# A change to a kernel

A Trainium2 kernel in raw Bass. Each change is traced through the code before it is run; then its result is given, and at the end why.

## The inputs

From the reference program:

~~~python
kernel_name = 'mk_xattn_ffn_d1_seqx_r2_7a6f9c'
~~~

The reference program's inputs, by name, type and shape:

~~~text
x: float32 [8, 1024, 512]
ctx_2048: float32 [8, 1601, 1024]
mask_BxS2_if0: int32 [8, 1601]
L0_xattn_W_in: float32 [512, 512]
L0_xattn_b_in: float32 [512]
L0_xattn_g_res: float32 [512]
L0_xattn_g_init: float32 [1024]
L0_ffn_Wq: float32 [512, 512]
L0_ffn_Wk: float32 [512, 512]
L0_ffn_Wv: float32 [512, 512]
L0_ffn_Wqa: float32 [512, 64]
L0_ffn_Wqb: float32 [64, 512]
L0_ffn_Wka: float32 [512, 64]
L0_ffn_Wkb: float32 [64, 512]
L0_ffn_Wg1a: float32 [512, 16]
L0_ffn_Wg1b: float32 [16, 512]
L0_ffn_bg1: float32 [512]
L0_ffn_Wg2a: float32 [512, 16]
L0_ffn_Wg2b: float32 [16, 512]
L0_ffn_bg2: float32 [512]
L0_ffn_We: float32 [512, 4]
L0_ffn_Wga: float32 [512, 64]
L0_ffn_Wgb: float32 [64, 512]
L0_ffn_norm_w: float32 [64]
L0_ffn_Wo: float32 [512, 512]
~~~

## The kernel

This version passes the check below. Parts that the changes do not touch are left out, as marked.

~~~python
import math
from contextlib import ExitStack
import concourse.bass as bass
from concourse import mybir
ALU = mybir.AluOpType
ACT = mybir.ActivationFunctionType
AX = mybir.AxisListType
F32 = mybir.dt.float32
BF16 = mybir.dt.bfloat16
I32 = mybir.dt.int32
LOOP_FROM, UNROLL = 4, 2
P = 128
D = 512
KC = D // P
H, DK = 8, 64
PAIRS = H // 2
NE = 4
SLOTS = 1 + NE
LORA, GLR = 64, 16
LN_EPS = 1e-5
RMS_EPS = 1e-5
NORMALIZER = 16.0
SCALE = DK ** -0.5
LOGP = -0.001
B_COEF = math.exp(LOGP)
SMALL = 5 + 5 + 5 + 2
LN_A = math.log(-math.expm1(LOGP))
def xattn_ffn(nc, x, ctx_in, lens, w_in, b_in, g_res, g_init, wq, wk, wv, wqa, wqb, wka, wkb,
              wg1a, wg1b, bg1, wg2a, wg2b, bg2, we, wga, wgb, norm_w, wo, out):
    B, S, _ = x.shape
    PLEN, DG = ctx_in.shape[1], ctx_in.shape[2]
    TB = S // P
    NT = B * TB
    LC = -(-PLEN // P)
    LCF = PLEN // P
    TAIL = PLEN - LCF * P
    NCOL = B * LC
# ... lines 38 to 41 left out
    with stack:
        def sb(name, shape, dt=F32):
            return stack.enter_context(nc.sbuf_tensor(name, shape, dt))
        def sem(name):
            return stack.enter_context(nc.semaphore(name))
        bank = [stack.enter_context(nc.psum_tensor(f"bank{i}", [P, D], F32)) for i in range(8)]
# ... lines 48 to 51 left out
        ones_b = sb("ones_b", [P, P], BF16)
        cum_mat = sb("cum_mat", [P, P])
        half_z = sb("half_z", [P, 2])
        sel_e = sb("sel_e", [NE, NE, P], BF16)
        rank = sb("rank", [P, NE])
        minus_half = sb("minus_half", [P, H])
        row_no = sb("row_no", [P, 1])
# ... lines 59 to 115 left out
        l_rank = sb("l_rank", [P, NE])
        l_best = sb("l_best", [P, 1])
        onehot = sb("onehot", [P, NE])
        fac = sb("fac", [P, 1])
        fac_q = sb("fac_q", [P, 1])
        onehot_t = sb("onehot_t", [NE, P], BF16)
        mask2 = sb("mask2", [P, 2, P])
        cum_mat2 = sb("cum_mat2", [P, P])
        z2_half = sb("z2_half", [P, 2, NE])
        mask_row = sb("mask_row", [P, NE, P])
        q1 = sb("q1", [P, D])
        k1 = sb("k1", [P, D])
        q2 = sb("q2", [P, D])
        v = sb("v", [P, 2, D])
        v_e = sb("v_e", [P, NE, D])
# ... lines 131 to 145 left out
        kt1 = sb("kt1", [P, 2, D])
        kt2 = sb("kt2", [P, 2, D])
        q1_t = sb("q1_t", [P, PAIRS, P])
        k1_t = sb("k1_t", [P, PAIRS, P])
        q2_t = sb("q2_t", [P, PAIRS, P])
        k2_t = sb("k2_t", [P, PAIRS, P])
        q2_te = sb("q2_te", [P, NE, PAIRS, P])
        att1 = sb("att1", [P, 2, PAIRS, P])
        att2 = sb("att2", [P, 2, PAIRS, P])
        state = sb("state", [P, PAIRS, SLOTS, DK])
        o = sb("o", [P, D])
        o_sq = sb("o_sq", [P, D])
        o_ss = sb("o_ss", [P, H])
        o_var = sb("o_var", [P, H])
# ... lines 160 to 162 left out
        res = sb("res", [P, 2, D])
        lens_i = lens_rows[0:NCOL, :]
        lens_i32 = lens_i
        lens_f = q2_te[0:NCOL, 0, 1, :]
        lens_t = q2_te[:, 0, 2, 0:NCOL]
        totals = q2_te[:, 0, 3, 0:NCOL].rearrange("p (b c) -> p b c", b=B)
        offs = q2_te[:, 1, 0, 0:NCOL].rearrange("p (b c) -> p b c", b=B)
        ends = q2_te[:, 1, 1, 0:NCOL].rearrange("p (b c) -> p b c", b=B)
        wrapped = q2_te[:, 1, 2, 0:NCOL]
        hi_no = q2_te[:, 1, 3, 0:NCOL]
        w_in_rows = ctx[:, :, :].rearrange("p a n -> p (a n)").rearrange("p (c n) -> p c n", c=KC)
        lo_no = q2_te[:, 2, 0, 0:NCOL]
        thr = q2_te[:, 2, 1, 0:TB + 1]
        col_no = q2_te[:, 2, 2, :]
        row_start = q2_te[:, 2, 3, 0:NT].rearrange("p (b t) -> p b t", b=B)
        before = q2_te[:, 3, 0, 0:NT].rearrange("p (b t) -> p b t", b=B)
        tile_tot = q2_te[:, 3, 1, 0:NT].rearrange("p (b t) -> p b t", b=B)
        row_first = q2_te[:, 3, 2, 0:NT].rearrange("p (b t) -> p b t", b=B)
        reached = v_e[:, 0:2, :].bitcast(BF16).rearrange("p a n -> p (a n)")[:, 0:NCOL * (TB + 1)]\
            .rearrange("p (c j) -> p c j", j=TB + 1)
        hi_hot = v_e[:, 2:4, :].bitcast(BF16).rearrange("p a n -> p (a n)")[:, 0:NCOL * TB]\
# ... lines 184 to 187 left out
        s = {n: sem(n) for n in """
# ... lines 189 to 195 left out
            q1_made k1_made v_made q1_copied k1_copied v_copied
            q2_made k2_made q2_copied k2_maxed k2_subbed k2_exped k2_summed k2_reced k2_faced
            g_normed sig_made silu_made
            hot_turned hot_t_made same_made same_used z2_made masks_made masks_copied
            gt1_made gt2_made dec_made gt1_exped gt2_exped dec_exped dec_kept
            qt1_made qt2_made k2d_made kt1_made kt2_made
            q1_turned k1_turned q2_turned k2_turned q1_t_made k1_t_made q2_t_made k2_t_made q2_te_made
            a1_made a2_made a1e_masked a1o_masked a2e_masked a2o_masked att_summed state_first o_made oe_copied o_copied o_sq_made kv0_made kv1_made kvd_made kv0_added kv1_added
            state_added state_made o_summed o_var_made o_rs_made o_gated_made o_n_made
            o_turned o_t_made y_made res_made
            """.split()}
# ... lines 207 to 214 left out
        def moved(eng, semaphores, tile, par):
            if not isinstance(tile, int) or tile >= 0:
                eng.wait_ge(semaphores[par], (tile - par) * 8 + 16)
        def at(eng, semaphore, tile):
            if isinstance(tile, int):
                if tile < 0:
                    return
                tile = min(tile, NT - 1)
            eng.wait_ge(semaphore, tile + 1)
        def heads(a):
            return a.rearrange("p (h d) -> p h d", h=H)
        def over_heads(col):
            return col.unsqueeze(2).to_broadcast([P, H, DK])
        def run(eng, step):
            for i in range(LOOP_FROM):
                step(i, i % UNROLL)
            with eng.Fori(LOOP_FROM, NT, UNROLL) as i:
                for u in range(UNROLL):
                    step(i + u, u)
            for i in range(NT, NT + 2):
                step(i, i % UNROLL)
        def live(tile):
            return not isinstance(tile, int) or 0 <= tile < NT
        block = stack.enter_context(nc.Block())
        @block.sync
        def _(sp):
            sp.wait_ge(s["consts_made"], 1)
            for b in range(B):
                sp.dma_start(lens_i[b * LCF:(b + 1) * LCF, :],
                             lens[b, 0:LCF * P].rearrange("(c k) -> c k", k=P)).then_inc(s["lens_in"], 16)
            sp.dma_start(lens_i[B * LCF:NCOL, 0:TAIL], lens[:, LCF * P:PLEN]).then_inc(s["lens_in"], 16)
            for dst, src in ((w_in_rows, w_in), (wq_s, wq), (wk_s, wk), (wv_s, wv), (wo_s, wo)):
                sp.dma_start(dst[:, :, :], src.rearrange("(c p) n -> p c n", p=P)).then_inc(s["weights_in"], 16)
            def load_x(t, par):
                at(sp, s["xb_made"], t - 2)
                at(sp, s["xhat_made"], t - 2)
                sp.dma_start(xs[:, par, :], x_rows[bass.ds(t * P, P), :]).then_inc(x_in[par], 16)
            def load_ctx(t, par):
                at(sp, s["dep_made"], t - 2)
                at(sp, s["ctx_sq"], t - 2)
                row = sp.value_load(first_row[0:1, bass.ds(t, 1)], min_val=0, max_val=B * PLEN - P)
                sp.dma_start(ctx[:, par, :], ctx_rows[bass.ds(row, P), :]).then_inc(ctx_loaded[par], 16)
            load_x(0, 0)
            sp.wait_ge(s["tables_ready"], 1)
            sp.wait_ge(s["w_in_turned"], 1)
            def step(i, u):
                if live(i):
                    load_ctx(i, u)
                if isinstance(i, int):
                    if i + 1 < NT:
                        load_x(i + 1, 1 - u)
                else:
                    load_x(i + 1, 1 - u)
                if live(i - 2):
                    at(sp, s["res_made"], i - 2)
                    sp.dma_start(out_rows[bass.ds((i - 2) * P, P), :], res[:, u, :]).then_inc(res_out[u], 16)
            for i in range(LOOP_FROM):
                step(i, i % 2)
            with sp.Fori(LOOP_FROM, NT - 2, 2) as i:
                for u in range(2):
                    step(i + u, u)
            for i in range(NT - 2, NT + 2):
                step(i, i % 2)
            for par in range(2):
                moved(sp, res_out, NT - 2 + par, par)
        @block.gpsimd
        def _(pool):
# ... lines 282 to 285 left out
            g.memset(ident[:, :], 0.0)
            g.memset(cum_mat[:, :], 0.0)
            g.memset(half_z[:, :], -1.0 / NORMALIZER)
            g.memset(sel_e[:, :, :], 0.0)
            g.memset(minus_half[:, :], -0.5)
            g.memset(last_row[:, :], 0.0)
            g.memset(bias_rows[:, :], 0.0)
# ... lines 293 to 308 left out
            def then(ins):
                nonlocal done
                done += 1
                ins.then_inc(s["consts_selected"], 1)
                pool.wait_ge(s["consts_selected"], done)
# ... lines 314 to 322 left out
                            fill=-1.0 / NORMALIZER, base=64, pattern=[[-1, P]], channel_multiplier=1))
            then(g.memset(half_z[64:P, 0:1], 0.0))
            then(g.memset(half_z[0:64, 1:2], 0.0))
            then(g.affine_select(out=sel_e[:, :, :], in_=sel_e[:, :, :], compare_op=ALU.not_equal, fill=1.0, base=0,
                            pattern=[[-1, NE], [0, P]], channel_multiplier=1))
            then(g.affine_select(out=last_row[:, :], in_=last_row[:, :], compare_op=ALU.not_equal, fill=1.0,
                            base=-(P - 1), pattern=[[0, 1]], channel_multiplier=1))
            then(g.affine_select(out=bias_rows[:, :], in_=bias_rows[:, :], compare_op=ALU.not_equal, fill=1.0,
# ... lines 331 to 368 left out
                    g.tensor_tensor(o_rs[:, :], o_var[:, :], minus_half[:, :], ALU.pow).then_inc(s["o_rs_made"], 1)
# ... lines 370 to 399 left out
        def _(act):
# ... lines 401 to 416 left out
            def step(i, u):
# ... lines 418 to 460 left out
                    at(act, s["silu_made"], b - 1)
                    sc.activation(sig[:, :], gate_l[:, 2, :], ACT.Exp, scale=-1.0).then_inc(s["sig_made"], 1)
                if live(c):
                    at(act, s["o_made"], c)
                    at(act, s["o_n_made"], c - 1)
                    oh = heads(o[:, :]).rearrange("p (a two) d -> p a two d", two=2)
                    sc.copy(oh[:, :, 0, :], bank[6][:, 0:PAIRS * DK].rearrange("p (a d) -> p a d", a=PAIRS)).then_inc(s["oe_copied"], 1)
                    sc.copy(oh[:, :, 1, :], bank[7][:, 0:PAIRS * DK].rearrange("p (a d) -> p a d", a=PAIRS)).then_inc(s["o_copied"], 1)
                    at(act, s["oe_copied"], c)
                    at(act, s["o_copied"], c)
                    at(act, s["o_summed"], c - 1)
                    sc.activation(o_sq[:, :], o[:, :], ACT.Square).then_inc(s["o_sq_made"], 1)
                if live(b):
                    at(act, s["gt1_made"], b)
                    at(act, s["q1_turned"], b - 1)
# ... lines 476 to 489 left out
                    for j in range(2):
                        last = sc.activation(dv[:, :, j, 1:SLOTS],
                                      bank[2][:, 8:8 + 2 * PAIRS * NE].rearrange("p (a j s) -> p a j s", a=PAIRS, j=2)[:, :, j, :],
                                      ACT.Exp)
                    last.then_inc(s["dec_exped"], 1)
                if live(a):
                    at(act, s["dep_made"], a)
                    at(act, s["dep_scaled"], a - 2)
                    sc.copy(depool[:, pa, :], bank[5][:, :]).then_inc(s["dep_copied"], 1)
                if live(b):
                    at(act, s["v_made"], b)
# ... lines 501 to 503 left out
                    for e in range(NE):
                        last = sc.mul(v_e[:, e, :], bank[3][:, :], onehot[:, e:e + 1])
                    last.then_inc(s["v_copied"], 1)
                    at(act, s["masks_made"], b)
                    at(act, s["q2_te_made"], b - 1)
                    sc.copy(mask_row[:, :, :], bank[4][:, :].rearrange("p (e t) -> p e t", e=NE)).then_inc(s["masks_copied"], 1)
                if live(c):
                    at(act, s["o_turned"], c)
                    at(act, s["y_made"], c - 1)
                    sc.copy(o_t[:, :, :], bank[6][:, :].rearrange("p (c t) -> p c t", c=KC)).then_inc(s["o_t_made"], 1)
                if live(b):
# ... lines 515 to 517 left out
                    at(act, s["k1_turned"], b)
                    sc.copy(k1_t[:, :, :], bank[4][:, :].rearrange("p (a t) -> p a t", a=PAIRS)).then_inc(s["k1_t_made"], 1)
                    at(act, s["q2_turned"], b)
                    at(act, s["q2_te_made"], b - 1)
                    sc.copy(q2_t[:, :, :], bank[5][:, :].rearrange("p (a t) -> p a t", a=PAIRS)).then_inc(s["q2_t_made"], 1)
                if live(a):
                    at(act, s["xn_turned"], a)
# ... lines 525 to 531 left out
        def _(pe):
            te = nc.tensor
            mm = te.matmul
            pe.wait_ge(s["consts_selected"], 13)
            pe.wait_ge(s["lens_float"], 1)
            te.transpose(bank[0][:, 0:NCOL], lens_f, ident[0:NCOL, 0:NCOL]).then_inc(s["lens_turned"], 1)
            pe.wait_ge(s["lens_turned"], 2)
            mm(bank[1][:, 0:NCOL], triu[:, :], lens_t, start=True, stop=True)
# ... lines 540 to 556 left out
            def rows(j):
                return slice(DK * j, DK * j + DK)
            def turn(bk, src):
                for k in range(KC):
                    last = te.transpose(bank[bk][:, k * P:(k + 1) * P], src[:, k * P:(k + 1) * P], ident[:, :])
                return last
            def product(bk, lhs_t, w):
                for k in range(KC):
                    last = mm(bank[bk][:, :], lhs_t[:, k, :], w[:, k, :], start=(k == 0), stop=(k == KC - 1))
                return last
            def step(i, u):
                a, b, c = i, i - 1, i - 2
                pa, pb, pc = u, 1 - u, u
                def attention(kt, qt, bk, made):
                    for pr in range(PAIRS):
                        for j in range(2):
                            last = mm(bank[bk + j][:, pr * P:(pr + 1) * P], kt[rows(j), pr, :], qt[rows(j), pr, :],
                                      start=True, stop=True)
                    last.then_inc(made, 1)
# ... lines 576 to 602 left out
                if live(b):
# ... lines 604 to 624 left out
                    mm(bank[1][:, :], low[96:96 + GLR + 1, P:2 * P], w_up[96:96 + GLR + 1, 1, :],
                       start=True, stop=True).then_inc(z_made[1], 1)
                if live(c):
                    at(pe, s["a2o_masked"], c)
                    at(pe, s["q1_copied"], c + 1)
                    at(pe, s["q2_te_made"], c)
                    at(pe, s["state_first"], c)
                    for pr in range(PAIRS):
                        for slot in range(SLOTS):
                            for j in range(2):
                                q = q1_t[rows(j), pr, :] if slot == 0 else q2_te[rows(j), slot - 1, pr, :]
                                mm(bank[6 + j][:, pr * DK:(pr + 1) * DK], q, state[rows(j), pr, slot, :],
                                   start=(slot == 0 and pr == 0), stop=False, skip_group_check=True)
                    pe.wait_ge(s["att_summed"], 2 * (c + 1))
                    for j in range(2):
                        for pr in range(PAIRS):
                            hd = slice((2 * pr + j) * DK, (2 * pr + j + 1) * DK)
                            last = mm(bank[6 + j][:, pr * DK:(pr + 1) * DK], att1[:, j, pr, :], v[:, pc, hd],
                                      start=False, stop=True, skip_group_check=True)
                    last.then_inc(s["o_made"], 1)
                    at(pe, s["q2_copied"], c + 1)
                    for bk, prs, made in ((4, (0, 1), s["kv0_made"]), (5, (2, 3), s["kv1_made"])):
                        if bk == 5:
                            at(pe, s["k2_subbed"], c + 1)
                        for n, pr in enumerate(prs):
                            for j in range(2):
                                hd = slice((2 * pr + j) * DK, (2 * pr + j + 1) * DK)
                                last = mm(bank[bk][rows(j), n * NE * DK:(n + 1) * NE * DK], kt2[:, pc, hd],
                                          v_e[:, :, hd], start=True, stop=True)
                        last.then_inc(made, 1)
                    at(pe, s["oe_copied"], c)
                    for pr in range(PAIRS):
                        for j in range(2):
                            hd = slice((2 * pr + j) * DK, (2 * pr + j + 1) * DK)
                            last = mm(bank[6][rows(j), pr * DK:(pr + 1) * DK], kt1[:, pc, hd], v[:, pc, hd],
                                      start=True, stop=True)
                    last.then_inc(s["kvd_made"], 1)
                if live(b):
                    at(pe, l_made[0], b)
                    mm(bank[0][:, :], cum_mat[:, :], gate_l[:, 0, :], start=True, stop=True).then_inc(s["gt1_made"], 1)
                    at(pe, l_made[1], b)
                    mm(bank[1][:, :], cum_mat2[:, :], gate_l[:, 1, :], start=True, stop=True).then_inc(s["gt2_made"], 1)
                    at(pe, l_made[2], b)
                    at(pe, s["g_normed"], b)
                    for pr in range(PAIRS):
                        mm(bank[2][:, 2 * pr:2 * pr + 2], gate_l[:, 0, pr * P:(pr + 1) * P], half_z[:, :],
                           start=True, stop=True)
                        last = mm(bank[2][:, 8 + 8 * pr:16 + 8 * pr], gate_l[:, 1, pr * P:(pr + 1) * P],
                                  z2_half[:, :, :].rearrange("p j e -> p (j e)"), start=True, stop=True)
                    last.then_inc(s["dec_made"], 1)
                if live(a):
                    at(pe, s["dep_w_made"], a)
                    at(pe, s["kv1_added"], a - 2)
                    at(pe, s["dep_copied"], a - 1)
                    mm(bank[5][:, :], w_depool[:, :], ctx[:, pa, 0:D], start=True, stop=False)
                    mm(bank[5][:, :], w_carry[96:P, :], depool[96:P, 1 - pa, :], start=False, stop=True,
                       tile_position=(96, 0)).then_inc(s["dep_made"], 1)
                if live(b):
                    at(pe, s["k1_copied"], b)
                    product(3, xn_t[:, pb], wv_s).then_inc(s["v_made"], 1)
                if live(a):
                    at(pe, s["o_copied"], a - 2)
                    at(pe, s["xhat_t_made"], a)
                    if not live(c):
                        at(pe, s["q1_copied"], a - 1)
                    product(7, xhat_t, w_in_s).then_inc(s["w_made"], 1)
                if live(b):
                    at(pe, s["kv0_added"], b - 1)
                    at(pe, s["q2_copied"], b)
                    for e in range(NE):
                        last = mm(bank[4][:, e * P:(e + 1) * P], sel_e[:, e, :], onehot_t[:, :], start=True, stop=True)
                    last.then_inc(s["masks_made"], 1)
                if live(c):
                    at(pe, s["o_n_made"], c)
                    at(pe, s["state_added"], c)
                    turn(6, o_n).then_inc(s["o_turned"], 1)
                if live(b):
                    at(pe, s["qt1_made"], b)
                    at(pe, s["v_copied"], b)
                    turn(3, e1p).then_inc(s["q1_turned"], 1)
                    at(pe, s["kt1_made"], b)
                    at(pe, s["masks_copied"], b)
                    turn(4, kt1[:, pb]).then_inc(s["k1_turned"], 1)
                if live(c):
                    at(pe, s["o_t_made"], c)
                    at(pe, s["dec_exped"], c + 1)
                    product(2, o_t, wo_s).then_inc(s["y_made"], 1)
                if live(b):
                    at(pe, s["qt2_made"], b)
                    at(pe, s["dep_copied"], b + 1)
                    turn(5, e2p).then_inc(s["q2_turned"], 1)
                if live(a):
                    at(pe, s["xn_made"], a)
                    at(pe, s["gt2_exped"], a - 1)
# ... lines 719 to 725 left out
        def _(dve):
            ve = nc.vector
            n = 0
            def then(ins):
                nonlocal n
                n += 1
                ins.then_inc(s["prologue_step"], 1)
                dve.wait_ge(s["prologue_step"], n)
# ... lines 734 to 739 left out
            def by_batch(ap):
                return ap[:, 0:B * LCF].rearrange("p (b c) -> p b c", b=B), ap[:, B * LCF:NCOL].unsqueeze(2)
# ... lines 742 to 771 left out
            ve.tensor_copy(first_row[:, :], row_first[0:1].rearrange("p b t -> p (b t)")).then_inc(s["tables_ready"], 1)
            then(ve.tensor_scalar(started[:, 0:NT], flat_before, 1.0, None, ALU.min))
            then(ve.tensor_scalar(unstarted[:, 0:NT], started[:, 0:NT], -1.0, 1.0, ALU.mult, ALU.add))
            dve.wait_ge(s["consts_selected"], 13)
            ve.memset(onehot[:, :], 0.0).then_inc(s["tables_ready"], 1)
            dve.wait_ge(s["small_in"], 16 * SMALL)
            ve.tensor_scalar(g_init_s[:, :], g_init_s[:, :], B_COEF, None, ALU.mult)
# ... lines 779 to 782 left out
            def step(i, u):
# ... lines 784 to 829 left out
                if live(b):
                    at(dve, s["l_best_made"], b)
                    at(dve, s["v_copied"], b - 1)
                    at(dve, s["hot_turned"], b - 1)
                    ve.tensor_scalar(onehot[:, :], l_rank[:, :], l_best[:, 0:1], None, ALU.is_equal).then_inc(s["onehot_made"], 1)
                if live(a):
                    at(dve, s["cum_made"], a)
                    at(dve, s["carry_made"], a - 1)
# ... lines 838 to 854 left out
                if live(b):
                    at(dve, s["l_exp_made"], b)
                    at(dve, s["kt2_made"], b - 1)
                    ve.reciprocal(fac[:, :], l_sum[:, :]).then_inc(s["fac_made"], 1)
                    at(dve, s["hot_turned"], b)
                    at(dve, s["masks_made"], b - 1)
                    ve.tensor_copy(onehot_t[:, :], bank[1][0:NE, P:2 * P]).then_inc(s["hot_t_made"], 1)
                    at(dve, s["fac_made"], b)
                    at(dve, s["q2_copied"], b - 1)
                    ve.tensor_scalar(fac_q[:, :], fac[:, :], SCALE, None, ALU.mult).then_inc(s["facq_made"], 1)
                    for j in (0, 2):
                        at(dve, z_made[j], b)
                        at(dve, (s["dec_made"], s["dec_made"], s["sig_made"])[j], b - 1)
                        ve.tensor_scalar(gate_l[:, j, :], bank[j][:, :], -1.0, 40.0, ALU.mult, ALU.min).then_inc(z_min[j], 1)
                if live(c):
                    at(dve, s["q2_t_made"], c)
                    at(dve, s["masks_copied"], c)
                    at(dve, s["o_made"], c - 1)
                    for e in range(NE):
                        last = ve.tensor_tensor(q2_te[:, e, :, :], q2_t[:, :, :],
                                                mask_row[:, e, :].unsqueeze(1).to_broadcast([P, PAIRS, P]), ALU.mult)
                    last.then_inc(s["q2_te_made"], 1)
                if live(b):
                    at(dve, s["same_made"], b)
                    at(dve, s["a2o_masked"], b - 2)
                    at(dve, s["gt2_made"], b - 1)
                    ve.tensor_tensor(mask2[:, pb, :], bank[1][:, 2 * P:3 * P], triu[:, :], ALU.mult)
                    ve.tensor_tensor(cum_mat2[:, :], bank[1][:, 2 * P:3 * P], cum_mat[:, :], ALU.mult).then_inc(s["same_used"], 1)
# ... lines 883 to 894 left out
                if live(b):
# ... lines 896 to 917 left out
                    at(dve, s["kt2_made"], b - 1)
                    ve.tensor_scalar(k2_fac[:, :], k2_rec[:, :], fac[:, 0:1], None, ALU.mult).then_inc(s["k2_faced"], 1)
                if live(c):
                    at(dve, s["o_made"], c)
                    at(dve, s["kv0_made"], c)
                    part = state[:, 0:2, 1:SLOTS, :]
                    ve.tensor_tensor(part, part, bank[4][:, :].rearrange("p (a e d) -> p a e d", a=2, e=NE),
                                     ALU.add).then_inc(s["kv0_added"], 1)
                    at(dve, s["o_sq_made"], c)
                    at(dve, s["o_var_made"], c - 1)
                    ve.tensor_reduce(o_ss[:, :], heads(o_sq[:, :]), AX.X, ALU.add).then_inc(s["o_summed"], 1)
                    at(dve, s["kv1_made"], c)
                    part = state[:, 2:4, 1:SLOTS, :]
                    ve.tensor_tensor(part, part, bank[5][:, :].rearrange("p (a e d) -> p a e d", a=2, e=NE),
                                     ALU.add).then_inc(s["kv1_added"], 1)
                    at(dve, s["o_summed"], c)
                    at(dve, s["o_rs_made"], c - 1)
                    ve.tensor_scalar(o_var[:, :], o_ss[:, :], 1.0 / DK, LN_EPS, ALU.mult, ALU.add).then_inc(s["o_var_made"], 1)
                    at(dve, s["kvd_made"], c)
                    part = state[:, :, 0, :]
                    ve.tensor_tensor(part, part, bank[6][:, 0:PAIRS * DK].rearrange("p (a d) -> p a d", a=PAIRS),
                                     ALU.add).then_inc(s["state_added"], 1)
                if live(b):
                    at(dve, s["gt1_exped"], b)
                    at(dve, s["q1_copied"], b)
# ... lines 943 to 949 left out
                    ve.tensor_scalar(dec_first[:, pb, :, :], dec[:, pb, 0, :, :], keep[:, bass.ds(b, 1)], None,
                                     ALU.mult).then_inc(s["dec_kept"], 1)
                if live(c):
                    at(dve, s["o_gated_made"], c)
                    at(dve, s["o_rs_made"], c)
                    at(dve, s["o_turned"], c - 1)
                    ve.tensor_tensor(heads(o_n[:, :]), heads(o[:, :]), over_heads(o_rs[:, :]),
# ... lines 957 to 987 left out
_INS = ['x', 'ctx_2048', 'mask_BxS2_if0', 'L0_xattn_W_in', 'L0_xattn_b_in', 'L0_xattn_g_res', 'L0_xattn_g_init',
# ... lines 989 to 991 left out
def kernel(**inputs):
# ... lines 993 to 997 left out
    for name in _INS:
        a = np.ascontiguousarray(inputs[name])
        arrays[f"in_{name}"] = a
        args.append(nc.dram_tensor(f"in_{name}", a.shape, mybir.dt.from_np(a.dtype), kind="ExternalInput").ap())
    out = nc.dram_tensor("out", inputs["x"].shape, F32, kind="ExternalOutput").ap()
# ... lines 1003 to 1006 left out
~~~

## The check

Each version is built for the chip and then run in the instruction-level simulator with its race detector on. The run must end, and the outputs must be finite and agree with the reference within bounds. A version can fail by a data race, a semaphore race, a deadlock, NaN or inf, wrong values, a read of memory that it has not written, or a refusal by the build. The simulator fills memory that was never written with NaN and refuses most reads of bytes that still belong to an earlier tile.

## Change 1, to the kernel above

~~~diff
--- before.py
+++ after.py
@@ -23,6 +23,7 @@
 SCALE = DK ** -0.5
 LOGP = -0.001
 B_COEF = math.exp(LOGP)
+SELECTED = 12
 SMALL = 5 + 5 + 5 + 2
 LN_A = math.log(-math.expm1(LOGP))
 def xattn_ffn(nc, x, ctx_in, lens, w_in, b_in, g_res, g_init, wq, wk, wv, wqa, wqb, wka, wkb,
@@ -52,7 +53,6 @@
         ones_b = sb("ones_b", [P, P], BF16)
         cum_mat = sb("cum_mat", [P, P])
         half_z = sb("half_z", [P, 2])
-        sel_e = sb("sel_e", [NE, NE, P], BF16)
         rank = sb("rank", [P, NE])
         minus_half = sb("minus_half", [P, H])
         row_no = sb("row_no", [P, 1])
@@ -116,13 +116,13 @@
         l_rank = sb("l_rank", [P, NE])
         l_best = sb("l_best", [P, 1])
         onehot = sb("onehot", [P, NE])
+        onehot_late = sb("onehot_late", [P, 2, NE])
         fac = sb("fac", [P, 1])
         fac_q = sb("fac_q", [P, 1])
         onehot_t = sb("onehot_t", [NE, P], BF16)
         mask2 = sb("mask2", [P, 2, P])
         cum_mat2 = sb("cum_mat2", [P, P])
         z2_half = sb("z2_half", [P, 2, NE])
-        mask_row = sb("mask_row", [P, NE, P])
         q1 = sb("q1", [P, D])
         k1 = sb("k1", [P, D])
         q2 = sb("q2", [P, D])
@@ -149,7 +149,7 @@
         k1_t = sb("k1_t", [P, PAIRS, P])
         q2_t = sb("q2_t", [P, PAIRS, P])
         k2_t = sb("k2_t", [P, PAIRS, P])
-        q2_te = sb("q2_te", [P, NE, PAIRS, P])
+        scratch = sb("scratch", [P, 4, 4, P])
         att1 = sb("att1", [P, 2, PAIRS, P])
         att2 = sb("att2", [P, 2, PAIRS, P])
         state = sb("state", [P, PAIRS, SLOTS, DK])
@@ -163,21 +163,21 @@
         res = sb("res", [P, 2, D])
         lens_i = lens_rows[0:NCOL, :]
         lens_i32 = lens_i
-        lens_f = q2_te[0:NCOL, 0, 1, :]
-        lens_t = q2_te[:, 0, 2, 0:NCOL]
-        totals = q2_te[:, 0, 3, 0:NCOL].rearrange("p (b c) -> p b c", b=B)
-        offs = q2_te[:, 1, 0, 0:NCOL].rearrange("p (b c) -> p b c", b=B)
-        ends = q2_te[:, 1, 1, 0:NCOL].rearrange("p (b c) -> p b c", b=B)
-        wrapped = q2_te[:, 1, 2, 0:NCOL]
-        hi_no = q2_te[:, 1, 3, 0:NCOL]
+        lens_f = scratch[0:NCOL, 0, 1, :]
+        lens_t = scratch[:, 0, 2, 0:NCOL]
+        totals = scratch[:, 0, 3, 0:NCOL].rearrange("p (b c) -> p b c", b=B)
+        offs = scratch[:, 1, 0, 0:NCOL].rearrange("p (b c) -> p b c", b=B)
+        ends = scratch[:, 1, 1, 0:NCOL].rearrange("p (b c) -> p b c", b=B)
+        wrapped = scratch[:, 1, 2, 0:NCOL]
+        hi_no = scratch[:, 1, 3, 0:NCOL]
         w_in_rows = ctx[:, :, :].rearrange("p a n -> p (a n)").rearrange("p (c n) -> p c n", c=KC)
-        lo_no = q2_te[:, 2, 0, 0:NCOL]
-        thr = q2_te[:, 2, 1, 0:TB + 1]
-        col_no = q2_te[:, 2, 2, :]
-        row_start = q2_te[:, 2, 3, 0:NT].rearrange("p (b t) -> p b t", b=B)
-        before = q2_te[:, 3, 0, 0:NT].rearrange("p (b t) -> p b t", b=B)
-        tile_tot = q2_te[:, 3, 1, 0:NT].rearrange("p (b t) -> p b t", b=B)
-        row_first = q2_te[:, 3, 2, 0:NT].rearrange("p (b t) -> p b t", b=B)
+        lo_no = scratch[:, 2, 0, 0:NCOL]
+        thr = scratch[:, 2, 1, 0:TB + 1]
+        col_no = scratch[:, 2, 2, :]
+        row_start = scratch[:, 2, 3, 0:NT].rearrange("p (b t) -> p b t", b=B)
+        before = scratch[:, 3, 0, 0:NT].rearrange("p (b t) -> p b t", b=B)
+        tile_tot = scratch[:, 3, 1, 0:NT].rearrange("p (b t) -> p b t", b=B)
+        row_first = scratch[:, 3, 2, 0:NT].rearrange("p (b t) -> p b t", b=B)
         reached = v_e[:, 0:2, :].bitcast(BF16).rearrange("p a n -> p (a n)")[:, 0:NCOL * (TB + 1)]\
             .rearrange("p (c j) -> p c j", j=TB + 1)
         hi_hot = v_e[:, 2:4, :].bitcast(BF16).rearrange("p a n -> p (a n)")[:, 0:NCOL * TB]\
@@ -196,11 +196,11 @@
             q1_made k1_made v_made q1_copied k1_copied v_copied
             q2_made k2_made q2_copied k2_maxed k2_subbed k2_exped k2_summed k2_reced k2_faced
             g_normed sig_made silu_made
-            hot_turned hot_t_made same_made same_used z2_made masks_made masks_copied
+            hot_turned hot_t_made same_made same_used z2_made
             gt1_made gt2_made dec_made gt1_exped gt2_exped dec_exped dec_kept
             qt1_made qt2_made k2d_made kt1_made kt2_made
-            q1_turned k1_turned q2_turned k2_turned q1_t_made k1_t_made q2_t_made k2_t_made q2_te_made
-            a1_made a2_made a1e_masked a1o_masked a2e_masked a2o_masked att_summed state_first o_made oe_copied o_copied o_sq_made kv0_made kv1_made kvd_made kv0_added kv1_added
+            q1_turned k1_turned q2_turned k2_turned q1_t_made k1_t_made q2_t_made k2_t_made
+            a1_made a2_made a1e_masked a1o_masked a2e_masked a2o_masked att_summed state_first o_even_made o_base_made o_base_copied o_half_made o_made o_sum o_sq_made kv0_made kv1_made kvd_made kv0_added kv1_added
             state_added state_made o_summed o_var_made o_rs_made o_gated_made o_n_made
             o_turned o_t_made y_made res_made
             """.split()}
@@ -221,6 +221,8 @@
                     return
                 tile = min(tile, NT - 1)
             eng.wait_ge(semaphore, tile + 1)
+        def summed(eng, tile, part=NE):
+            eng.wait_ge(s["o_sum"], NE * tile + part)
         def heads(a):
             return a.rearrange("p (h d) -> p h d", h=H)
         def over_heads(col):
@@ -257,13 +259,10 @@
             load_x(0, 0)
             sp.wait_ge(s["tables_ready"], 1)
             sp.wait_ge(s["w_in_turned"], 1)
+            load_ctx(0, 0)
             def step(i, u):
-                if live(i):
-                    load_ctx(i, u)
-                if isinstance(i, int):
-                    if i + 1 < NT:
-                        load_x(i + 1, 1 - u)
-                else:
+                if not isinstance(i, int) or i + 1 < NT:
+                    load_ctx(i + 1, 1 - u)
                     load_x(i + 1, 1 - u)
                 if live(i - 2):
                     at(sp, s["res_made"], i - 2)
@@ -286,7 +285,6 @@
             g.memset(ident[:, :], 0.0)
             g.memset(cum_mat[:, :], 0.0)
             g.memset(half_z[:, :], -1.0 / NORMALIZER)
-            g.memset(sel_e[:, :, :], 0.0)
             g.memset(minus_half[:, :], -0.5)
             g.memset(last_row[:, :], 0.0)
             g.memset(bias_rows[:, :], 0.0)
@@ -323,8 +321,6 @@
                             fill=-1.0 / NORMALIZER, base=64, pattern=[[-1, P]], channel_multiplier=1))
             then(g.memset(half_z[64:P, 0:1], 0.0))
             then(g.memset(half_z[0:64, 1:2], 0.0))
-            then(g.affine_select(out=sel_e[:, :, :], in_=sel_e[:, :, :], compare_op=ALU.not_equal, fill=1.0, base=0,
-                            pattern=[[-1, NE], [0, P]], channel_multiplier=1))
             then(g.affine_select(out=last_row[:, :], in_=last_row[:, :], compare_op=ALU.not_equal, fill=1.0,
                             base=-(P - 1), pattern=[[0, 1]], channel_multiplier=1))
             then(g.affine_select(out=bias_rows[:, :], in_=bias_rows[:, :], compare_op=ALU.not_equal, fill=1.0,
@@ -461,15 +457,9 @@
                     at(act, s["silu_made"], b - 1)
                     sc.activation(sig[:, :], gate_l[:, 2, :], ACT.Exp, scale=-1.0).then_inc(s["sig_made"], 1)
                 if live(c):
-                    at(act, s["o_made"], c)
+                    at(act, s["o_base_made"], c)
                     at(act, s["o_n_made"], c - 1)
-                    oh = heads(o[:, :]).rearrange("p (a two) d -> p a two d", two=2)
-                    sc.copy(oh[:, :, 0, :], bank[6][:, 0:PAIRS * DK].rearrange("p (a d) -> p a d", a=PAIRS)).then_inc(s["oe_copied"], 1)
-                    sc.copy(oh[:, :, 1, :], bank[7][:, 0:PAIRS * DK].rearrange("p (a d) -> p a d", a=PAIRS)).then_inc(s["o_copied"], 1)
-                    at(act, s["oe_copied"], c)
-                    at(act, s["o_copied"], c)
-                    at(act, s["o_summed"], c - 1)
-                    sc.activation(o_sq[:, :], o[:, :], ACT.Square).then_inc(s["o_sq_made"], 1)
+                    sc.copy(o[:, :], bank[6][:, :]).then_inc(s["o_base_copied"], 1)
                 if live(b):
                     at(act, s["gt1_made"], b)
                     at(act, s["q1_turned"], b - 1)
@@ -492,6 +482,10 @@
                                       bank[2][:, 8:8 + 2 * PAIRS * NE].rearrange("p (a j s) -> p a j s", a=PAIRS, j=2)[:, :, j, :],
                                       ACT.Exp)
                     last.then_inc(s["dec_exped"], 1)
+                if live(c):
+                    summed(act, c)
+                    at(act, s["o_summed"], c - 1)
+                    sc.activation(o_sq[:, :], o[:, :], ACT.Square).then_inc(s["o_sq_made"], 1)
                 if live(a):
                     at(act, s["dep_made"], a)
                     at(act, s["dep_scaled"], a - 2)
@@ -504,9 +498,6 @@
                     for e in range(NE):
                         last = sc.mul(v_e[:, e, :], bank[3][:, :], onehot[:, e:e + 1])
                     last.then_inc(s["v_copied"], 1)
-                    at(act, s["masks_made"], b)
-                    at(act, s["q2_te_made"], b - 1)
-                    sc.copy(mask_row[:, :, :], bank[4][:, :].rearrange("p (e t) -> p e t", e=NE)).then_inc(s["masks_copied"], 1)
                 if live(c):
                     at(act, s["o_turned"], c)
                     at(act, s["y_made"], c - 1)
@@ -518,7 +509,6 @@
                     at(act, s["k1_turned"], b)
                     sc.copy(k1_t[:, :, :], bank[4][:, :].rearrange("p (a t) -> p a t", a=PAIRS)).then_inc(s["k1_t_made"], 1)
                     at(act, s["q2_turned"], b)
-                    at(act, s["q2_te_made"], b - 1)
                     sc.copy(q2_t[:, :, :], bank[5][:, :].rearrange("p (a t) -> p a t", a=PAIRS)).then_inc(s["q2_t_made"], 1)
                 if live(a):
                     at(act, s["xn_turned"], a)
@@ -532,7 +522,7 @@
         def _(pe):
             te = nc.tensor
             mm = te.matmul
-            pe.wait_ge(s["consts_selected"], 13)
+            pe.wait_ge(s["consts_selected"], SELECTED)
             pe.wait_ge(s["lens_float"], 1)
             te.transpose(bank[0][:, 0:NCOL], lens_f, ident[0:NCOL, 0:NCOL]).then_inc(s["lens_turned"], 1)
             pe.wait_ge(s["lens_turned"], 2)
@@ -626,39 +616,34 @@
                        start=True, stop=True).then_inc(z_made[1], 1)
                 if live(c):
                     at(pe, s["a2o_masked"], c)
-                    at(pe, s["q1_copied"], c + 1)
-                    at(pe, s["q2_te_made"], c)
                     at(pe, s["state_first"], c)
-                    for pr in range(PAIRS):
-                        for slot in range(SLOTS):
-                            for j in range(2):
-                                q = q1_t[rows(j), pr, :] if slot == 0 else q2_te[rows(j), slot - 1, pr, :]
-                                mm(bank[6 + j][:, pr * DK:(pr + 1) * DK], q, state[rows(j), pr, slot, :],
-                                   start=(slot == 0 and pr == 0), stop=False, skip_group_check=True)
-                    pe.wait_ge(s["att_summed"], 2 * (c + 1))
-                    for j in range(2):
+                    def dense(j):
                         for pr in range(PAIRS):
                             hd = slice((2 * pr + j) * DK, (2 * pr + j + 1) * DK)
-                            last = mm(bank[6 + j][:, pr * DK:(pr + 1) * DK], att1[:, j, pr, :], v[:, pc, hd],
-                                      start=False, stop=True, skip_group_check=True)
-                    last.then_inc(s["o_made"], 1)
-                    at(pe, s["q2_copied"], c + 1)
-                    for bk, prs, made in ((4, (0, 1), s["kv0_made"]), (5, (2, 3), s["kv1_made"])):
-                        if bk == 5:
+                            last = mm(bank[6][:, hd], q1_t[rows(j), pr, :], state[rows(j), pr, 0, :],
+                               start=(j == 0 and pr == 0), stop=(j == 1), skip_group_check=True)
+                        return last
+                    dense(0).then_inc(s["o_even_made"], 1)
+                    for j in range(2):
+                        pe.wait_ge(s["att_summed"], 2 * c + 1 + j)
+                        for pr in range(PAIRS):
+                            hd = slice((2 * pr + j) * DK, (2 * pr + j + 1) * DK)
+                            mm(bank[6][:, hd], att1[:, j, pr, :], v[:, pc, hd],
+                               start=False, stop=(j == 0), skip_group_check=True)
+                    at(pe, s["o_even_made"], c)
+                    dense(1).then_inc(s["o_base_made"], 1)
+                    at(pe, s["q1_copied"], c + 1)
+                    at(pe, s["k1_copied"], c + 1)
+                    for half, banks in ((0, (7, 3)), (1, (4, 5))):
+                        if half == 1:
+                            at(pe, s["q2_copied"], c + 1)
                             at(pe, s["k2_subbed"], c + 1)
-                        for n, pr in enumerate(prs):
+                        for n in range(2):
                             for j in range(2):
-                                hd = slice((2 * pr + j) * DK, (2 * pr + j + 1) * DK)
-                                last = mm(bank[bk][rows(j), n * NE * DK:(n + 1) * NE * DK], kt2[:, pc, hd],
-                                          v_e[:, :, hd], start=True, stop=True)
-                        last.then_inc(made, 1)
-                    at(pe, s["oe_copied"], c)
-                    for pr in range(PAIRS):
-                        for j in range(2):
-                            hd = slice((2 * pr + j) * DK, (2 * pr + j + 1) * DK)
-                            last = mm(bank[6][rows(j), pr * DK:(pr + 1) * DK], kt1[:, pc, hd], v[:, pc, hd],
-                                      start=True, stop=True)
-                    last.then_inc(s["kvd_made"], 1)
+                                pr = 2 * half + n
+                                last = mm(bank[banks[j]][:, n * NE * DK:(n + 1) * NE * DK], q2_t[rows(j), pr, :],
+                                          state[rows(j), pr, 1:SLOTS, :], start=True, stop=True)
+                        last.then_inc((s["o_half_made"], s["o_made"])[half], 1)
                 if live(b):
                     at(pe, l_made[0], b)
                     mm(bank[0][:, :], cum_mat[:, :], gate_l[:, 0, :], start=True, stop=True).then_inc(s["gt1_made"], 1)
@@ -672,9 +657,10 @@
                         last = mm(bank[2][:, 8 + 8 * pr:16 + 8 * pr], gate_l[:, 1, pr * P:(pr + 1) * P],
                                   z2_half[:, :, :].rearrange("p j e -> p (j e)"), start=True, stop=True)
                     last.then_inc(s["dec_made"], 1)
+                if live(c):
+                    summed(pe, c)
                 if live(a):
                     at(pe, s["dep_w_made"], a)
-                    at(pe, s["kv1_added"], a - 2)
                     at(pe, s["dep_copied"], a - 1)
                     mm(bank[5][:, :], w_depool[:, :], ctx[:, pa, 0:D], start=True, stop=False)
                     mm(bank[5][:, :], w_carry[96:P, :], depool[96:P, 1 - pa, :], start=False, stop=True,
@@ -682,18 +668,27 @@
                 if live(b):
                     at(pe, s["k1_copied"], b)
                     product(3, xn_t[:, pb], wv_s).then_inc(s["v_made"], 1)
-                if live(a):
-                    at(pe, s["o_copied"], a - 2)
+                if live(c):
+                    for bk, prs, made in ((4, (0, 1), s["kv0_made"]), (5, (2, 3), s["kv1_made"])):
+                        if bk == 5:
+                            at(pe, s["dep_copied"], c + 2)
+                        for n, pr in enumerate(prs):
+                            for j in range(2):
+                                hd = slice((2 * pr + j) * DK, (2 * pr + j + 1) * DK)
+                                last = mm(bank[bk][rows(j), n * NE * DK:(n + 1) * NE * DK], kt2[:, pc, hd],
+                                          v_e[:, :, hd], start=True, stop=True)
+                        last.then_inc(made, 1)
+                    for pr in range(PAIRS):
+                        for j in range(2):
+                            hd = slice((2 * pr + j) * DK, (2 * pr + j + 1) * DK)
+                            last = mm(bank[6][rows(j), pr * DK:(pr + 1) * DK], kt1[:, pc, hd], v[:, pc, hd],
+                                      start=True, stop=True)
+                    last.then_inc(s["kvd_made"], 1)
+                if live(a):
                     at(pe, s["xhat_t_made"], a)
                     if not live(c):
                         at(pe, s["q1_copied"], a - 1)
                     product(7, xhat_t, w_in_s).then_inc(s["w_made"], 1)
-                if live(b):
-                    at(pe, s["kv0_added"], b - 1)
-                    at(pe, s["q2_copied"], b)
-                    for e in range(NE):
-                        last = mm(bank[4][:, e * P:(e + 1) * P], sel_e[:, e, :], onehot_t[:, :], start=True, stop=True)
-                    last.then_inc(s["masks_made"], 1)
                 if live(c):
                     at(pe, s["o_n_made"], c)
                     at(pe, s["state_added"], c)
@@ -703,7 +698,7 @@
                     at(pe, s["v_copied"], b)
                     turn(3, e1p).then_inc(s["q1_turned"], 1)
                     at(pe, s["kt1_made"], b)
-                    at(pe, s["masks_copied"], b)
+                    at(pe, s["kv0_added"], b - 1)
                     turn(4, kt1[:, pb]).then_inc(s["k1_turned"], 1)
                 if live(c):
                     at(pe, s["o_t_made"], c)
@@ -712,6 +707,7 @@
                 if live(b):
                     at(pe, s["qt2_made"], b)
                     at(pe, s["dep_copied"], b + 1)
+                    at(pe, s["kv1_added"], b - 1)
                     turn(5, e2p).then_inc(s["q2_turned"], 1)
                 if live(a):
                     at(pe, s["xn_made"], a)
@@ -772,7 +768,7 @@
             ve.tensor_copy(first_row[:, :], row_first[0:1].rearrange("p b t -> p (b t)")).then_inc(s["tables_ready"], 1)
             then(ve.tensor_scalar(started[:, 0:NT], flat_before, 1.0, None, ALU.min))
             then(ve.tensor_scalar(unstarted[:, 0:NT], started[:, 0:NT], -1.0, 1.0, ALU.mult, ALU.add))
-            dve.wait_ge(s["consts_selected"], 13)
+            dve.wait_ge(s["consts_selected"], SELECTED)
             ve.memset(onehot[:, :], 0.0).then_inc(s["tables_ready"], 1)
             dve.wait_ge(s["small_in"], 16 * SMALL)
             ve.tensor_scalar(g_init_s[:, :], g_init_s[:, :], B_COEF, None, ALU.mult)
@@ -831,6 +827,7 @@
                     at(dve, s["l_best_made"], b)
                     at(dve, s["v_copied"], b - 1)
                     at(dve, s["hot_turned"], b - 1)
+                    ve.tensor_scalar(onehot_late[:, pb, :], l_rank[:, :], l_best[:, 0:1], None, ALU.is_equal)
                     ve.tensor_scalar(onehot[:, :], l_rank[:, :], l_best[:, 0:1], None, ALU.is_equal).then_inc(s["onehot_made"], 1)
                 if live(a):
                     at(dve, s["cum_made"], a)
@@ -857,7 +854,7 @@
                     at(dve, s["kt2_made"], b - 1)
                     ve.reciprocal(fac[:, :], l_sum[:, :]).then_inc(s["fac_made"], 1)
                     at(dve, s["hot_turned"], b)
-                    at(dve, s["masks_made"], b - 1)
+                    at(dve, s["same_made"], b - 1)
                     ve.tensor_copy(onehot_t[:, :], bank[1][0:NE, P:2 * P]).then_inc(s["hot_t_made"], 1)
                     at(dve, s["fac_made"], b)
                     at(dve, s["q2_copied"], b - 1)
@@ -866,14 +863,6 @@
                         at(dve, z_made[j], b)
                         at(dve, (s["dec_made"], s["dec_made"], s["sig_made"])[j], b - 1)
                         ve.tensor_scalar(gate_l[:, j, :], bank[j][:, :], -1.0, 40.0, ALU.mult, ALU.min).then_inc(z_min[j], 1)
-                if live(c):
-                    at(dve, s["q2_t_made"], c)
-                    at(dve, s["masks_copied"], c)
-                    at(dve, s["o_made"], c - 1)
-                    for e in range(NE):
-                        last = ve.tensor_tensor(q2_te[:, e, :, :], q2_t[:, :, :],
-                                                mask_row[:, e, :].unsqueeze(1).to_broadcast([P, PAIRS, P]), ALU.mult)
-                    last.then_inc(s["q2_te_made"], 1)
                 if live(b):
                     at(dve, s["same_made"], b)
                     at(dve, s["a2o_masked"], b - 2)
@@ -918,25 +907,21 @@
                     at(dve, s["kt2_made"], b - 1)
                     ve.tensor_scalar(k2_fac[:, :], k2_rec[:, :], fac[:, 0:1], None, ALU.mult).then_inc(s["k2_faced"], 1)
                 if live(c):
-                    at(dve, s["o_made"], c)
-                    at(dve, s["kv0_made"], c)
-                    part = state[:, 0:2, 1:SLOTS, :]
-                    ve.tensor_tensor(part, part, bank[4][:, :].rearrange("p (a e d) -> p a e d", a=2, e=NE),
-                                     ALU.add).then_inc(s["kv0_added"], 1)
-                    at(dve, s["o_sq_made"], c)
-                    at(dve, s["o_var_made"], c - 1)
-                    ve.tensor_reduce(o_ss[:, :], heads(o_sq[:, :]), AX.X, ALU.add).then_inc(s["o_summed"], 1)
-                    at(dve, s["kv1_made"], c)
-                    part = state[:, 2:4, 1:SLOTS, :]
-                    ve.tensor_tensor(part, part, bank[5][:, :].rearrange("p (a e d) -> p a e d", a=2, e=NE),
-                                     ALU.add).then_inc(s["kv1_added"], 1)
-                    at(dve, s["o_summed"], c)
-                    at(dve, s["o_rs_made"], c - 1)
-                    ve.tensor_scalar(o_var[:, :], o_ss[:, :], 1.0 / DK, LN_EPS, ALU.mult, ALU.add).then_inc(s["o_var_made"], 1)
-                    at(dve, s["kvd_made"], c)
-                    part = state[:, :, 0, :]
-                    ve.tensor_tensor(part, part, bank[6][:, 0:PAIRS * DK].rearrange("p (a d) -> p a d", a=PAIRS),
-                                     ALU.add).then_inc(s["state_added"], 1)
+                    at(dve, s["o_half_made"], c)
+                    at(dve, s["o_base_copied"], c)
+                    for e in range(NE):
+                        if e > 0:
+                            summed(dve, c, e)
+                        for n, bk in enumerate((7, 3, 4, 5)):
+                            if e == 0 and n == 2:
+                                at(dve, s["o_made"], c)
+                            def part(whole):
+                                return whole.rearrange("p (a j d) -> p a j d", a=PAIRS, j=2)[
+                                    :, 2 * (n // 2):2 * (n // 2) + 2, n % 2, :]
+                            last = ve.scalar_tensor_tensor(
+                                part(o[:, :]), bank[bk][:, :].rearrange("p (a e d) -> p a e d", a=2, e=NE)[:, :, e, :],
+                                onehot_late[:, pc, e:e + 1], part(o[:, :]), ALU.mult, ALU.add)
+                        last.then_inc(s["o_sum"], 1)
                 if live(b):
                     at(dve, s["gt1_exped"], b)
                     at(dve, s["q1_copied"], b)
@@ -950,6 +935,24 @@
                     ve.tensor_scalar(dec_first[:, pb, :, :], dec[:, pb, 0, :, :], keep[:, bass.ds(b, 1)], None,
                                      ALU.mult).then_inc(s["dec_kept"], 1)
                 if live(c):
+                    at(dve, s["o_sq_made"], c)
+                    at(dve, s["o_var_made"], c - 1)
+                    ve.tensor_reduce(o_ss[:, :], heads(o_sq[:, :]), AX.X, ALU.add).then_inc(s["o_summed"], 1)
+                    at(dve, s["kv0_made"], c)
+                    kept = state[:, 0:2, 1:SLOTS, :]
+                    ve.tensor_tensor(kept, kept, bank[4][:, :].rearrange("p (a e d) -> p a e d", a=2, e=NE),
+                                     ALU.add).then_inc(s["kv0_added"], 1)
+                    at(dve, s["o_summed"], c)
+                    at(dve, s["o_rs_made"], c - 1)
+                    ve.tensor_scalar(o_var[:, :], o_ss[:, :], 1.0 / DK, LN_EPS, ALU.mult, ALU.add).then_inc(s["o_var_made"], 1)
+                    at(dve, s["kv1_made"], c)
+                    kept = state[:, 2:4, 1:SLOTS, :]
+                    ve.tensor_tensor(kept, kept, bank[5][:, :].rearrange("p (a e d) -> p a e d", a=2, e=NE),
+                                     ALU.add).then_inc(s["kv1_added"], 1)
+                    at(dve, s["kvd_made"], c)
+                    kept = state[:, :, 0, :]
+                    ve.tensor_tensor(kept, kept, bank[6][:, 0:PAIRS * DK].rearrange("p (a d) -> p a d", a=PAIRS),
+                                     ALU.add).then_inc(s["state_added"], 1)
                     at(dve, s["o_gated_made"], c)
                     at(dve, s["o_rs_made"], c)
                     at(dve, s["o_turned"], c - 1)
~~~

### Trace

1. Hunks in order.
   - `SELECTED = 12` replaces 13; `sel_e`, its memset and its select go.
   - `onehot_late [P,2,NE]` is added; `mask_row` goes; `q2_te` becomes `scratch` at the same size.
   - Semaphores for masks, `q2_te` and `o` copies go; `o_even_made`, `o_base_made`, `o_base_copied`, `o_half_made`, `o_sum` come.
   - SP loads ctx one tile earlier.
   - ACT copies whole bank 6 into `o`, and squares later.
   - PE builds the base in bank 6 and the expert products in banks 7, 3, 4, 5; kv and kvd move after `v_made`.
   - DVE writes `onehot_late`, sums experts into `o`, and adds kv later.

2. Constants. One `then(` is removed, so 13 selections become 12, and both printed waits use `SELECTED`. The prologue views keep their indices inside `scratch`. Per partition 1024 B and 2048 B go and 32 B come, so space shrinks.

3. SP. `load_ctx(0, 0)` follows the `w_in_turned` wait, so the `w_in_rows` alias in ctx is dead. Step 0 loads tile 1 into half 1, with `at` on tile -1 returning. Step 4 loads tile 5 into half 1 after `dep_made` and `ctx_sq` of tile 3, the last user of that half. Step NT-2 loads NT-1; step NT-1 loads nothing. Could SP block on `dep_made` i-1 before storing i-2? PE makes that in its step i-1 and needs only ctx i-1, issued in SP step i-2. No cycle.

4. Bank 6. `dense(0)` for pr=0 has `start=True`, which clears the bits of the whole bank; all later writes have `start=False`. Columns of head 2pr are overwritten by dense, then added to by `att1`. Odd heads are overwritten by `att1` j=1, then added to by `dense(1)`. Row tiles 0-63 and 64-127 both write bank 6, which the Trainium skill's PSUM page forbids at the same time. Between them stand full-K matmuls and `at(pe, s["o_even_made"], c)`. The following full-K `att1` matmuls use all row groups, including those of `dense(1)`, and matmuls complete in program order as the TensorE page states. That is sound.

5. `att_summed` waits are 2c+1 and 2c+2: for c=0, 1 then 2. The old wait was 2(c+1). The incrementing lines are left out; two ordered increments, j=0 first, fit the count.

6. Expert banks. For half 0, j=0 goes to bank 7 and j=1 to bank 3; for half 1, banks 4 and 5. Each row tile has its own bank. Output is 256 columns at n*256, moving operand `[64,4,64]`. Bank 7 held q1 (`q1_copied` c+1), bank 3 k1 (`k1_copied` c+1), bank 4 q2 and bank 5 k2; all four waits are printed. `k1_copied` is now awaited before `gt1_made`; would its producer need `gt1_made`? That line is left out; a copy of k1 has no evident need of it.

7. DVE sum. `part` gives `[P,2,64]`: n=0 takes pairs 0-1 even from bank 7, n=1 odd from 3, n=2 pairs 2-3 even from 4, n=3 odd from 5. This matches step 6. One operand is PSUM, the others SBUF, so the operands are legal. Slot e is scaled by the token's one-hot, equal to masking q2 by token. For c=0, waits are 1, 2, 3 between rounds and 4 at readers; c=1 ends at 8. `o_base_copied` precedes the first read of `o`.

8. `onehot_late`. At step i half 1-u is written for b; at step i+1 pc is 1-u, the same half. Tile 0 is written at step 1 and read at step 2. Is the DVE read after the DVE write fenced? The next instruction increments `onehot_made`, and DVE later waits on `hot_turned` b, behind that increment. Closed by that round trip.

9. Bank reuse. `summed(pe, c)` stands before dep (5), v (3), kv0 (4), kvd (6) and w (7), and follows the reads of all of them, bank 6 through `o_base_copied`. kv1 waits `dep_copied` c+2, clamped at the end. `turn(4)` waits `kv0_added` b-1, `turn(5)` waits `kv1_added` b-1, `turn(6)` waits `state_added`. The old `kv1_added` a-2 before dep is replaced, because PE waited for it in the previous step before `q2_turned`.

10. SBUF reuse. `q2_t` is now read by the expert products; ACT overwrites it after `q2_turned` b, later on PE, so dropping `q2_te_made` is harmless. `q1_t` likewise. State is added to only after DVE has waited `o_made` c, and `state_first` covered all slots before. `onehot_t` now waits `same_made` b-1, its remaining visible reader, though the PE reader lines are left out. `kt1`, `kt2` and `v` have two halves.

11. `v_e` has one copy. kv0 and kv1 of c read it, and now come after `v_made` of b. ACT overwrites `v_e` for b after `at(act, s["v_made"], b)`. Formerly PE order made that wait enough; now it does not, since kv1 of c may still run. `dep_copied` does not help: it releases kv1 rather than following it. Closure needs a wait that covers kv1 of b-1, such as one on `kv1_made` or `kvd_made` of b-1, among the three hidden lines between `v_made` and the `v_e` loop. Those must hold the copy of `v` and a wait for `onehot_made`; one line remains. The kernel does elsewhere name redundant buffer waits (`at(dve, s["o_made"], c - 1)` before `q2_te`, already implied by `q2_t_made` c), so such a wait would fit. The printed lines neither prove nor deny it.

12. Deadlock. ACT: `o_base_made` c, exps of b, `summed` c, `dep_copied` a, `v_made` b. PE: base, experts, gates of b, `summed`, dep, v, kv. DVE: experts of c, then `gt1_exped` b, then `o_sq_made` c. DVE needs only `o_made` and ACT's copy for the sum; ACT's exps need gates that PE issues before `summed`. A wait by ACT on `kv1_made` b-1 would be met, as `dep_copied` is already given. No cycle in the printed lines.

13. `o` and `o_sq`. The square waits `summed` c and `o_summed` c-1; the copy into `o` waits `o_n_made` c-1. `o_n` reads `o` after `o_sq_made` c. Ordered.

14. Weighing. The riskiest access is the `v_e` overwrite in step 11; a data race follows if the hidden lines lack a wait on the kv matmuls. The line count and the habit of naming buffer waits make a closure more likely than not. Next is the position of `k1_copied` in step 6. Among visible new accesses the expert banks are riskiest, and `summed(pe, c)` closes them. The forecast leans to a pass, with a data race as the main alternative.

Verdict before the run: it passes the check (chance of passing: 66 in 100).

### Result

The version passed the check.

## Why change 1 passed

A near version failed with a data race:

~~~text
PsumBankConflict: PSUM bank conflict (core 0): PE WRITE(bank6) and the earlier PE WRITE(bank6) both use PSUM bank 6, partitions 0-31, and nothing orders them: the earlier instruction is PE instruction #263 and engine PE is only synchronized with PE instructions through #256. PSUM collision: two Tensor Engine matmuls from different row tiles (stationary operands at SBUF partitions 0 and 64, tiling mode 64x128) write the same PSUM bank quadrant (partitions 0-127 and 0-127) without ordering. The PE array runs different row tiles of one tiling mode concurrently; on trn2 this is NRT error 1004 (PSUM_COLLISION) at 4 or more fp32 columns per matmul and silently wrong sums at 1-2 columns.
[cut]
~~~

From that version to this one:

~~~diff
--- before.py
+++ after.py
@@ -201,5 +201,5 @@
             qt1_made qt2_made k2d_made kt1_made kt2_made
             q1_turned k1_turned q2_turned k2_turned q1_t_made k1_t_made q2_t_made k2_t_made
-            a1_made a2_made a1e_masked a1o_masked a2e_masked a2o_masked att_summed state_first o_base_made o_base_copied o_half_made o_made o_sum o_sq_made kv0_made kv1_made kvd_made kv0_added kv1_added
+            a1_made a2_made a1e_masked a1o_masked a2e_masked a2o_masked att_summed state_first o_even_made o_base_made o_base_copied o_half_made o_made o_sum o_sq_made kv0_made kv1_made kvd_made kv0_added kv1_added
             state_added state_made o_summed o_var_made o_rs_made o_gated_made o_n_made
             o_turned o_t_made y_made res_made
@@ -624,5 +624,5 @@
                                start=(j == 0 and pr == 0), stop=(j == 1), skip_group_check=True)
                         return last
-                    dense(0)
+                    dense(0).then_inc(s["o_even_made"], 1)
                     for j in range(2):
                         pe.wait_ge(s["att_summed"], 2 * c + 1 + j)
@@ -631,4 +631,5 @@
                             mm(bank[6][:, hd], att1[:, j, pr, :], v[:, pc, hd],
                                start=False, stop=(j == 0), skip_group_check=True)
+                    at(pe, s["o_even_made"], c)
                     dense(1).then_inc(s["o_base_made"], 1)
                     at(pe, s["q1_copied"], c + 1)
~~~

The easiest place to break was bank 6. The kernel before the change kept the row tiles apart: slot 0 wrote `bank[6 + j]`. Now both halves of `dense` write `bank[6]`: `dense(0)` has stationary operands at partitions 0-63, `dense(1)` at 64-127.

The rule comes from the message and from the PSUM page: matmuls of different row tiles of one tiling mode may not write one bank quadrant unordered, and software must order them. The message names "stationary operands at SBUF partitions 0 and 64, tiling mode 64x128". The pair is likely a `dense(0)` matmul, the earlier #263, and a `dense(1)` matmul. PE was synchronized only through #256.

The near version already had the eight `att1` matmuls and the `att_summed` waits between the two halves. The checker did not take them as order. The lines that differ are `dense(0).then_inc(s["o_even_made"], 1)` and `at(pe, s["o_even_made"], c)`, a completion increment and a wait before `dense(1)`.

The TensorE page says matmuls complete in program order, yet the message treats the pair as unordered. Whether the chip would collide across the `att1` matmuls is not run. The expert products need no such wait, since each row tile has its own bank: 7 and 3, then 4 and 5.

The trace in hindsight. The forecast was right. Step 4 decided it by quoting the `o_even_made` wait, but it gave equal credit to the wrong support.

Step 4: "use all row groups" and "complete in program order" followed by "That is sound": the near version had both and failed, so of the supports that step 4 names only the semaphore wait satisfies the checker.

Step 9: "PE waited for it in the previous step": that step waited for `kv1_added` a-3, not a-2. That suffices, because kv1 of a-2 now follows dep.

Step 3: "needs only ctx i-1": the dep matmuls also follow `summed(pe, c)`, `dep_w_made` and `dep_copied`.

Steps 5, 6, 10 and 11 rested partly on left-out lines, and "one line remains" in step 11 was a guess. The pass shows no race on `v_e` in the simulator. Step 14 ranked `v_e` and the expert banks above bank 6.

To carry over. When a change makes K=64 matmuls of one tiling mode at partitions 0 and 64 write one PSUM bank quadrant, look for a wait on a completion semaphore or an explicit drain between the two row tiles; full-K matmuls in between did not count as order for this checker.
